# A change to a kernel

A Trainium2 kernel in Tile. Each change is traced through the code before it is run; then its result is given, and at the end why.

## The inputs

From the reference program:

~~~python
kernel_name = 'mk_macaron_d1_jaxref_r8_cac156'
_drawn_inputs = setup_inputs
def setup_inputs(seed: int=0):
    np.random.seed(seed)
    _w = jnp.asarray
    def _L0_attn_setup():
        import jax, jax.numpy as jnp
        import numpy as np
        B, M, D, H, K, V = (4, 256, 128, 16, 64, 64)
        key = jax.random.key(seed)
        ks = jax.random.split(key, 5)
        return {'x': jax.random.normal(ks[0], (B, M, D), dtype=jnp.float32), 'P_q': jax.random.normal(ks[1], (H, D, K), dtype=jnp.float32) * 0.02, 'P_k': jax.random.normal(ks[2], (H, D, K), dtype=jnp.float32) * 0.02, 'P_v': jax.random.normal(ks[3], (H, D, V), dtype=jnp.float32) * 0.02, 'P_o': jax.random.normal(ks[4], (H, D, V), dtype=jnp.float32) * 0.02}
    _L0_attn_in = _L0_attn_setup()
    def _L0_ffn_setup():
        import jax, jax.numpy as jnp
        import numpy as np
        B, S, H = (2, 256, 128)
        E, F, K = (64, 64, 8)
        G, TG = (8, 4)
        SCALE = 2.5
        F_SH = 64
        def _gate(x, gate_w, gate_bias):
            scores = jax.nn.sigmoid(x @ gate_w.T)
            sc = scores + gate_bias[None, :]
            T = x.shape[0]
            group_scores = jax.lax.top_k(sc.reshape(T, G, E // G), 2)[0].sum(-1)
            _, gidx = jax.lax.top_k(group_scores, TG)
            gmask = jnp.zeros((T, G), sc.dtype).at[jnp.arange(T)[:, None], gidx].set(1.0)
            smask = jnp.repeat(gmask, E // G, axis=1)
            masked = jnp.where(smask > 0, sc, -jnp.inf)
            _, tidx = jax.lax.top_k(masked, K)
            tw = jnp.take_along_axis(scores, tidx, axis=1)
            tw = tw / (tw.sum(-1, keepdims=True) + 1e-20)
            return (tidx, tw * SCALE)
        key = jax.random.key(seed)
        ks = jax.random.split(key, 9)
        def w(k, shape, fan_in):
            return jax.random.normal(k, shape, jnp.float32) / np.float32(np.sqrt(fan_in))
        return {'hidden_states': jax.random.normal(ks[0], (B, S, H), jnp.float32), 'gate_w': w(ks[1], (E, H), H), 'gate_bias': jax.random.normal(ks[2], (E,), jnp.float32) * 0.01, 'We_gate': w(ks[3], (E, H, F), H), 'We_up': w(ks[4], (E, H, F), H), 'We_down': w(ks[5], (E, F, H), F), 'Ws_gate': w(ks[6], (H, F_SH), H), 'Ws_up': w(ks[7], (H, F_SH), H), 'Ws_down': w(ks[8], (F_SH, H), F_SH)}
    _L0_ffn_in = _L0_ffn_setup()
    _d = {'L0_attn_x': _L0_attn_in['x'], 'L0_attn_P_q': _L0_attn_in['P_q'], 'L0_attn_P_k': _L0_attn_in['P_k'], 'L0_attn_P_v': _L0_attn_in['P_v'], 'L0_attn_P_o': _L0_attn_in['P_o'], 'L0_ffn_gate_w': _L0_ffn_in['gate_w'], 'L0_ffn_gate_bias': _L0_ffn_in['gate_bias'], 'L0_ffn_We_gate': _L0_ffn_in['We_gate'], 'L0_ffn_We_up': _L0_ffn_in['We_up'], 'L0_ffn_We_down': _L0_ffn_in['We_down'], 'L0_ffn_Ws_gate': _L0_ffn_in['Ws_gate'], 'L0_ffn_Ws_up': _L0_ffn_in['Ws_up'], 'L0_ffn_Ws_down': _L0_ffn_in['Ws_down']}
    _x0 = _d['L0_attn_x']
    _d['L0_attn_x'] = jax.random.normal(jax.random.fold_in(jax.random.key(seed), 1), (16, 256, 128), dtype=_x0.dtype)
    del _x0
    return _d
def setup_inputs(seed=0):
    import zlib
    import numpy as np
    out = dict(_drawn_inputs(seed))
    spreads = {}
    factors = {'L0_attn_P_q': 6.67, 'L0_attn_P_k': 8.0}
    for name, (base, spread) in spreads.items():
        noise = np.random.default_rng([zlib.crc32(name.encode()), seed]).standard_normal(out[name].shape)
        drawn = base * np.exp(spread * noise) if base else spread * noise
        out[name] = jnp.asarray(drawn.astype(out[name].dtype))
    for name, factor in factors.items():
        out[name] = (out[name] * factor).astype(out[name].dtype)
    return out
~~~

## The kernel

This version passes the check below.

~~~python
from contextlib import ExitStack
import concourse.bass as bass
import concourse.tile as tile
from concourse import mybir
from concourse.bass import ds
from concourse.bass_types import dram_disjoint_views
from concourse.masks import make_identity
from concourse._compat import with_exitstack
F32 = mybir.dt.float32
F16 = mybir.dt.float16
BF16 = mybir.dt.bfloat16
I32 = mybir.dt.int32
AF = mybir.ActivationFunctionType
ALU = mybir.AluOpType
AX = mybir.AxisListType
ENG = mybir.EngineType
PSUM = bass.MemoryType.PSUM
P = 128
D = 128
B = 16
H = 16
NE = 64
G = 8
EPG = 8
SCALE = 2.5
EPS = 1e-5
NT = 32
CHUNKS = ((4, 12, 16), (12, 16, 4))
SIZES = sorted(CHUNKS[0], reverse=True)
SLOT = tuple(tuple(SIZES.index(n) if SIZES.count(n) == 1 else SIZES.index(n) + c[:i].count(n) for i, n in enumerate(c)) for c in CHUNKS)
START = tuple(tuple(sum(c[:i]) for i in range(len(c))) for c in CHUNKS)
NC = len(SIZES)
CTM = SIZES[0]
WS = 16.0
YSC = 0.5 / (WS * WS)
BIG = 1.0e30
LAG = 4
NP = B * H // 2
PPB = H // 2
@with_exitstack
def kernel_body(
    ctx: ExitStack,
    tc: tile.TileContext,
    x_in: bass.AP,
    P_q: bass.AP,
    P_k: bass.AP,
    P_v: bass.AP,
    P_o: bass.AP,
    gate_w: bass.AP,
    gate_bias: bass.AP,
    We_gate: bass.AP,
    We_up: bass.AP,
    We_down: bass.AP,
    Ws_gate: bass.AP,
    Ws_up: bass.AP,
    Ws_down: bass.AP,
    out: bass.AP,
):
    nc = tc.nc
    V, S, PE, GP = nc.vector, nc.scalar, nc.tensor, nc.gpsimd
    ctx.enter_context(tc.manual_schedule(engines={ENG.PE, ENG.DVE, ENG.Activation, ENG.Pool, ENG.SP}))
    const = ctx.enter_context(tc.tile_pool(name="const", bufs=1))
    wk = ctx.enter_context(tc.tile_pool(name="wk", bufs=2))
    rt = ctx.enter_context(tc.tile_pool(name="rt", bufs=1))
    ps = ctx.enter_context(tc.tile_pool(name="ps", bufs=2, space=PSUM))
    PSB = {"A": 2, "B": 2, "C": 2, "D": 1, "E": 1}
    def pst(tag, shape, dt=F32):
        return ps.tile(shape, dt, tag=tag, name="ps" + tag, bufs=PSB[tag])
    hops, moves = [], []
    def advance(q, n):
        while n > 0 and q:
            if next(q[0], q) is q:
                q.pop(0)
            else:
                n -= 1
    def tick(nh, nm):
        advance(hops, nh)
        advance(moves, nm)
    def stagger(gens, gap):
        live, k = [], 0
        gens = list(gens)
        while gens or live:
            if gens and k % gap == 0:
                live.append(gens.pop(0))
            k += 1
            for g in list(live):
                if next(g, live) is live:
                    live.remove(g)
            yield
    X = const.tile([P, NT, D], F32, name="X")
    xv = x_in.rearrange("b (c p) d -> p (b c) d", p=P)
    ov = out.rearrange("b (c p) d -> p (b c) d", p=P)
    def load_x(a, b):
        nc.sync.dma_start(out=X[:, a:b, :], in_=xv[:, a:b, :])
    load_x(0, CHUNKS[0][0])
    gwf = const.tile([NE, D], F32, name="gwf")
    nc.sync.dma_start(out=gwf, in_=gate_w)
    idf = const.tile([P, P], F32, name="idf")
    make_identity(nc, idf)
    id16 = const.tile([P, P], F16, name="id16")
    V.tensor_copy(id16, idf)
    zrow = const.tile([P, 192], F32, name="zrow")
    GP.memset(zrow, 0.0)
    cmask = const.tile([P, 2 * P], F32, name="cmask")
    GP.memset(cmask[:, :P], 0.0)
    GP.affine_select(cmask[:, P:], zrow[:, :P], pattern=[[-1, P]], compare_op=ALU.is_ge, fill=-BIG, base=0, channel_multiplier=1)
    onef = wk.tile([P, P], F32, tag="xn", name="onef", bufs=4)
    GP.memset(onef, 1.0)
    ones16 = const.tile([P, P], F16, name="ones16")
    V.tensor_copy(ones16, onef)
    trf = wk.tile([P, P], F32, tag="xn", name="trf", bufs=4)
    GP.affine_select(trf, onef, pattern=[[1, P]], compare_op=ALU.is_gt, fill=0.0, base=0, channel_multiplier=-1)
    tri16 = const.tile([P, P], F16, name="tri16")
    V.tensor_copy(tri16, trf)
    th128 = const.tile([P, G, CTM], F32, name="th128")
    GP.iota(th128, pattern=[[0, G], [128, CTM]], base=0, channel_multiplier=0, allow_small_or_imprecise_dtypes=True)
    biasb = const.tile([P, NE], F32, name="biasb")
    XS = [nc.dram_tensor(f"xslots{c}", ((4 * n + 7) * P, 192), F32, kind="Internal").ap() for c, n in enumerate(SIZES)]
    YS = [nc.dram_tensor(f"yslots{c}", ((4 * n + 7) * P, D), F32, kind="Internal").ap() for c, n in enumerate(SIZES)]
    def clear_slots(c):
        nc.sync.dma_start(out=XS[c].rearrange("(p a) b -> p a b", p=P), in_=zrow.unsqueeze(1).to_broadcast([P, 4 * SIZES[c] + 7, 192]))
    XV = [dram_disjoint_views(XS[c][:, :], SIZES[c] * 4) for c in range(NC)]
    OG, OU, OD = 0, 1024, 2048
    WA = const.tile([P, G, 3072], F16, name="WA")
    WAd = WA[:, :, OD : OD + 1024].rearrange("p g (c t d) -> p g c t d", c=4, t=2)
    def split(dst_h, dst_l, src, scale=WS):
        S.activation(dst_h, src, AF.Copy, scale=scale)
        V.scalar_tensor_tensor(dst_l, src, scale, dst_h, ALU.mult, ALU.subtract)
    gw = const.tile([P, 2, NE], F16, name="gw")
    wsg = const.tile([P, 2, 128], F16, name="wsg")
    wsd = const.tile([P, 2, 128], F16, name="wsd")
    def load_router():
        st = wk.tile([P, 512], F32, tag="yg", name="wst", bufs=2)
        nc.sync.dma_start(out=st[:, 0:64], in_=Ws_gate)
        nc.sync.dma_start(out=st[:, 64:128], in_=Ws_up)
        nc.sync.dma_start(out=st[0:64, 128:256], in_=Ws_down)
        nc.sync.dma_start(out=st[64:128, 128:256], in_=Ws_down)
        nc.sync.dma_start(out=biasb, in_=gate_bias.rearrange("(a e) -> a e", a=1).to_broadcast([P, NE]))
        yield
        pt = pst("D", [P, 512])
        PE.transpose(pt[:, :NE], gwf, idf[:NE, :NE])
        split(gw[:, 0, :], gw[:, 1, :], pt[:, :NE])
        yield
        split(wsg[:, 0, :], wsg[:, 1, :], st[:, 0:128])
        yield
        split(wsd[:, 0, :], wsd[:, 1, :], st[:, 128:256])
    stages = ("yg", 2), ("xr", 4), ("ys", 4), ("s", 3), ("h", 3)
    stages = [t for k in range(4) for t in stages if k < t[1]]
    AHEAD = 8
    def staged(items):
        sts = []
        for k, (load, use) in enumerate(items):
            tag, bufs = stages[k % len(stages)]
            st = wk.tile([P, 512], F32, tag=tag, name="wst", bufs=bufs)
            load(st)
            sts.append((use, st))
            if len(sts) > AHEAD:
                use, st = sts.pop(0)
                use(st)
                yield
        for use, st in sts:
            use(st)
            yield
    def ffn_weights():
        down = We_down.rearrange("(g c t) f d -> t f g c d", g=G, c=4)
        def items(g):
            for o, w in ((OG, We_gate), (OU, We_up)):
                wv = w.rearrange("(g e) d f -> d g e f", g=G)[:, g]
                yield (lambda st, wv=wv: nc.sync.dma_start(out=st.rearrange("p (e f) -> p e f", e=EPG), in_=wv),
                       lambda st, o=o: split(WA[:, g, o : o + 512], WA[:, g, o + 512 : o + 1024], st))
            def load(st):
                for t in range(2):
                    nc.sync.dma_start(out=st[t * 64 : t * 64 + 64, :].rearrange("p (c d) -> p c d", c=4), in_=down[t, :, g])
            yield load, lambda st: split(WAd[:, g, :, 0, :], WAd[:, g, :, 1, :], st.rearrange("p (c d) -> p c d", c=4))
        return staged([i for g in range(G) for i in items(g)])
    wq = const.tile([P, 2, 1024], F16, name="wq")
    wkk = const.tile([P, 2, 1024], F16, name="wkk")
    wv_ = const.tile([P, 2, 1024], F16, name="wv_")
    wo = const.tile([P, 2, 8, 128], F16, name="wo")
    def attn_weights():
        def load(st, w, q):
            nc.sync.dma_start(out=st.rearrange("p (h k) -> p h k", h=8), in_=w.rearrange("h d k -> d h k")[:, q * 8 : q * 8 + 8, :])
        todo = [(w, dst, sc, q) for dst, w, sc in ((wq, P_q, WS), (wkk, P_k, WS), (wv_, P_v, 64.0), (wo, P_o, 64.0)) for q in range(2)]
        nxt = None
        for w, dst, sc, q in todo + [(None,) * 4]:
            if w is not None:
                st = wk.tile([P, 512], F32, tag="ob", name="wst", bufs=2)
                load(st, w, q)
            if nxt is not None:
                yield from nxt
            if w is None:
                return
            nxt = attn_split(st, dst, sc, q)
    def attn_split(st, dst, sc, q):
        if dst is wo:
            pt = pst("C", [P, 512])
            for j in range(4):
                PE.transpose(pt[:, j * 128 : j * 128 + 128], st[:, j * 128 : j * 128 + 128], idf)
            split(wo[:, 0, q * 4 : q * 4 + 4, :].rearrange("p a b -> p (a b)"), wo[:, 1, q * 4 : q * 4 + 4, :].rearrange("p a b -> p (a b)"), pt, sc)
        else:
            split(dst[:, 0, q * 512 : q * 512 + 512], dst[:, 1, q * 512 : q * 512 + 512], st, sc)
        yield
    def ln_stats(t0, n, tag, res):
        st = wk.tile([P, n, 6], F32, tag="lb", name="bn", bufs=2)
        mv = wk.tile([P, n, 2], F32, tag=tag + "m", name="mv", bufs=2)
        rs = wk.tile([P, n], F32, tag=tag + "r", name="rs", bufs=2)
        res.extend((mv, rs))
        for i in range(n):
            V.bn_stats(st[:, i, :], X[:, t0 + i, :])
            V.bn_aggr(mv[:, i, :], st[:, i, :])
            if i % 4 == 3:
                yield
        w = wk.tile([P, 4, n], F32, tag="lw", name="lw", bufs=1)
        v, yi, a, b = (w[:, k, :] for k in range(4))
        V.tensor_scalar(v, mv[:, :, 1], EPS, None, ALU.add)
        V.tensor_scalar(yi.bitcast(I32), v.bitcast(I32), 1, None, ALU.logical_shift_right)
        V.tensor_scalar(rs.bitcast(I32), yi.bitcast(I32), -1.0, float(0x5F3759DF), ALU.mult, ALU.add)
        for _ in range(3):
            V.tensor_mul(a, rs, rs)
            V.scalar_tensor_tensor(b, a, -0.5, v, ALU.mult, ALU.mult)
            V.scalar_tensor_tensor(rs, b, 1.5, rs, ALU.add, ALU.mult)
    def normalize(items, mv, rs, tag="xn", bufs=4):
        xns = []
        for t, i, _, _ in items:
            xn = wk.tile([P, D], F32, tag=tag, name="xn", bufs=bufs)
            V.tensor_scalar(xn, X[:, t, :], mv[:, i, 0:1], rs[:, i : i + 1], ALU.subtract, ALU.mult)
            xns.append(xn)
        yield
        for (t, i, h, l), xn in zip(items, xns):
            S.copy(h, xn)
            GP.tensor_sub(l, xn, h)
    def tokens(t0, a, n, r16, mv, rs, th, tag, exp):
        yield from normalize([(t0 + i, i, r16[:, i, 0:128], r16[:, i, 128:256]) for i in range(a, a + n)], mv, rs)
        yield
        yield
        pt = pst(tag, [P, n, 2, 128], F16)
        for i in range(n):
            for k in range(2):
                PE.transpose(pt[:, i, k, :], r16[:, a + i, k * 128 : k * 128 + 128], id16)
        xT = wk.tile([P, n, 2, 128], F16, tag="t1", name="xTr", bufs=3)
        S.copy(xT, pt)
        yield
        pl = pst(tag, [P, n, NE])
        for i in range(n):
            PE.matmul(pl[:, i, :], xT[:, i, 0, :], gw[:, 0, :], start=True, stop=False)
            PE.matmul(pl[:, i, :], xT[:, i, 1, :], gw[:, 0, :], start=False, stop=False)
            PE.matmul(pl[:, i, :], xT[:, i, 0, :], gw[:, 1, :], start=False, stop=True)
        S.activation(th, pl, AF.Tanh, scale=0.5 / WS)
        yield
        pg = pst(tag, [P, n, 128])
        for i in range(n):
            PE.matmul(pg[:, i, :], xT[:, i, 0, :], wsg[:, 0, :], start=True, stop=False)
            PE.matmul(pg[:, i, :], xT[:, i, 1, :], wsg[:, 0, :], start=False, stop=False)
            PE.matmul(pg[:, i, :], xT[:, i, 0, :], wsg[:, 1, :], start=False, stop=True)
        s = wk.tile([P, n, 64], F32, tag="ss", name="ss", bufs=1)
        hm = wk.tile([P, n, 64], F32, tag="sh", name="sh", bufs=1)
        if exp:
            S.activation(s, pg[:, :, 0:64], AF.Tanh, scale=0.5 / WS)
            V.scalar_tensor_tensor(s, s, 1.0, pg[:, :, 0:64], ALU.add, ALU.mult)
            V.scalar_tensor_tensor(hm, s, 0.5 / WS, pg[:, :, 64:128], ALU.mult, ALU.mult)
        else:
            S.activation(s, pg[:, :, 0:64], AF.Silu, scale=1.0 / WS)
            V.tensor_mul(hm, pg[:, :, 64:128], s)
        yield
        ph = pst(tag, [P, 2, 128])
        for j in range(n // 2):
            PE.transpose(ph[:, j, :], hm[:, 2 * j : 2 * j + 2, :].rearrange("p a b -> p (a b)"), idf)
        hh = wk.tile([P, 2, 128], F16, tag="shh", name="shh", bufs=1)
        hl = wk.tile([P, 2, 128], F16, tag="shl", name="shl", bufs=1)
        S.copy(hh[:, : n // 2], ph[:, : n // 2])
        V.tensor_sub(hl[:, : n // 2], ph[:, : n // 2], hh[:, : n // 2])
        yield
        for k in range(2):
            r = slice(64 * k, 64 * k + 64)
            py = pst(tag, [P, n // 2, 128])
            for j in range(n // 2):
                PE.matmul(py[:, j, :], hh[r, j, :], wsd[r, 0, :], start=True, stop=False)
                PE.matmul(py[:, j, :], hl[r, j, :], wsd[r, 0, :], start=False, stop=False)
                PE.matmul(py[:, j, :], hh[r, j, :], wsd[r, 1, :], start=False, stop=True)
            xs = X[:, t0 + a + k : t0 + a + n : 2, :]
            V.scalar_tensor_tensor(xs, py, YSC, xs, ALU.mult, ALU.add)
            yield
    def choose(th, HT, rows, sel):
        N = HT * G
        sg = th
        V.tensor_scalar(sg, th, 0.5, 0.5, ALU.mult, ALU.add)
        sc = rt.tile([P, N, EPG], F32, tag="r2", name="sc")
        sc3 = sc.rearrange("p (t g) e -> p t (g e)", t=HT)
        V.tensor_tensor(sc3, sg, biasb.unsqueeze(1).to_broadcast([P, HT, NE]), ALU.add)
        yield
        mm = rt.tile([P, 2, N, 4], F32, tag="r17", name="mm")
        mx, mn = mm[:, 0], mm[:, 1]
        V.tensor_tensor(mx, sc[:, :, 0:4], sc[:, :, 4:8], ALU.max)
        V.tensor_tensor(mn, sc[:, :, 0:4], sc[:, :, 4:8], ALU.min)
        mq = rt.tile([P, 4, N, 2], F32, tag="r0", name="mq")
        m2, n2, l2 = mq[:, 0], mq[:, 1], mq[:, 2]
        V.tensor_tensor(m2, mx[:, :, 0:2], mx[:, :, 2:4], ALU.max)
        V.tensor_tensor(n2, mx[:, :, 0:2], mx[:, :, 2:4], ALU.min)
        yield
        V.tensor_tensor(l2, mn[:, :, 0:2], mn[:, :, 2:4], ALU.max)
        V.tensor_tensor(l2, l2, n2, ALU.max)
        m1 = rt.tile([P, N], F32, tag="r8", name="m1")
        n1 = rt.tile([P, N], F32, tag="r9", name="n1")
        V.tensor_tensor(m1, m2[:, :, 0], m2[:, :, 1], ALU.max)
        V.tensor_tensor(n1, m2[:, :, 0], m2[:, :, 1], ALU.min)
        l1 = rt.tile([P, N], F32, tag="r10", name="l1")
        V.tensor_tensor(l1, l2[:, :, 0], l2[:, :, 1], ALU.max)
        V.tensor_tensor(l1, l1, n1, ALU.max)
        gs = rt.tile([P, HT, G], F32, tag="r11", name="gs")
        V.tensor_tensor(gs.rearrange("p t g -> p (t g)"), m1, l1, ALU.add)
        yield
        g8 = rt.tile([P, HT, G], F32, tag="r12", name="g8")
        for t in range(HT):
            V.max(g8[:, t, :], gs[:, t, :])
        V.memset(g8[:, :, 4:8], -2.0 * BIG)
        yield
        gr = rt.tile([P, HT, G], F32, tag="r13", name="gr")
        for t in range(HT):
            V.match_replace(gr[:, t, :], g8[:, t, :], gs[:, t, :], -BIG)
        yield
        gbig = rt.tile([P, N], F32, tag="r10", name="gbig")
        self = sel.rearrange("p t g -> p (t g)")
        V.tensor_scalar(self, gr.rearrange("p t g -> p (t g)"), -0.5 * BIG, None, ALU.is_lt)
        V.tensor_scalar(gbig, self, 2.0 * BIG, -BIG, ALU.mult, ALU.add)
        mk = rt.tile([P, N, EPG], F32, tag="r0", name="mk")
        V.tensor_tensor(mk, sc, gbig.unsqueeze(2).to_broadcast([P, N, EPG]), ALU.min)
        mk3 = mk.rearrange("p (t g) e -> p t (g e)", t=HT)
        yield
        e8 = rt.tile([P, HT, 8], F32, tag="r9", name="e8")
        mr = rt.tile([P, HT, NE], F32, tag="r17", name="mr")
        for t in range(HT):
            V.max(e8[:, t, :], mk3[:, t, :])
            V.match_replace(mr[:, t, :], e8[:, t, :], mk3[:, t, :], -2.0 * BIG)
            if t % 4 == 3:
                yield
        V.scalar_tensor_tensor(mr, mr, -1.5 * BIG, sg, ALU.is_lt, ALU.mult)
        ws = rt.tile([P, HT], F32, tag="r18", name="ws")
        V.tensor_reduce(ws, mr, AX.X, ALU.add)
        yield
        V.tensor_scalar(ws, ws, 1e-20, None, ALU.add)
        V.reciprocal(ws, ws)
        V.tensor_scalar(ws, ws, SCALE, None, ALU.mult)
        V.tensor_tensor(rows, mr, ws.unsqueeze(2).to_broadcast([P, HT, NE]), ALU.mult)
        yield
    def route(c, f, res, tags, gap, exp):
        t0, CT, xc = START[f][c], CHUNKS[f][c], SLOT[f][c]
        ST = 4 * CT + 7
        rows = rt.tile([P, CT, 192], F32, tag=f"rows{xc}", name="rows", bufs=1)
        r16 = rows[:, :, 0:128].bitcast(F16)
        stats = []
        yield from ln_stats(t0, CT, "lf", stats)
        mv, rs = stats
        sel = rt.tile([P, CT, G], F16, tag="r15", name="sel")
        parts = [(ho, min(8, CT - ho)) for ho in range(0, CT, 8)]
        ths = {}
        def group(k, a, n):
            ho, HT = parts[a // 8]
            if a == ho:
                ths[ho] = rt.tile([P, HT, NE], F32, tag="th", name="th", bufs=2)
            return tokens(t0, a, n, r16, mv, rs, ths[ho][:, a - ho : a - ho + n, :], tags[k % len(tags)], exp)
        def choices():
            for ho, HT in parts:
                while seen[0] < ho + HT:
                    yield
                yield from choose(ths[ho], HT, rows[:, ho : ho + HT, 128:192], sel[:, ho : ho + HT, :])
        seen = [0]
        def counted(k, a, n):
            yield from group(k, a, n)
            seen[0] = a + n
        ch = choices()
        more = True
        for _ in stagger([counted(k, a, min(4, CT - a)) for k, a in enumerate(range(0, CT, 4))], gap):
            more = more and next(ch, ch) is not ch
            yield
        if more:
            yield from ch
        cum = rt.tile([P, CT + 1, G], F16, tag="r19", name="cum")
        V.memset(cum[:, 0, :], 0.0)
        for t in range(CT):
            V.tensor_tensor(cum[:, t + 1, :], cum[:, t, :], sel[:, t, :], ALU.add)
        yield
        pr = pst(tags[0], [P, (CT + 1) * G])
        PE.matmul(pr[:, : CT * G], ones16, cum[:, :CT, :].rearrange("p t g -> p (t g)"), start=True, stop=False)
        PE.matmul(pr[:, : CT * G], tri16, sel.rearrange("p t g -> p (t g)"), start=False, stop=True)
        PE.matmul(pr[:, CT * G :], ones16, cum[:, CT, :], start=True, stop=True)
        rank = rt.tile([P, CT + 1, G], F32, tag="r20", name="rank")
        S.copy(rank.rearrange("p t g -> p (t g)"), pr)
        iotile = rt.tile([P, ST, G - 1], F32, tag="r17", name="iotile")
        GP.iota(iotile, pattern=[[1, ST], [0, G - 1]], base=0, channel_multiplier=0, allow_small_or_imprecise_dtypes=True)
        yield
        tg = rt.tile([P, G, CT], F32, tag="r11", name="tg")
        V.tensor_tensor(tg, rank[:, CT, :].unsqueeze(2).to_broadcast([P, G, CT]), th128[:, :, :CT], ALU.is_gt)
        end = rt.tile([P, 4, G], F32, tag="r22", name="end")
        V.tensor_reduce(end[:, 0, :], tg, AX.X, ALU.add)
        for k, d in enumerate((1, 2, 4)):
            V.tensor_copy(end[:, k + 1, :d], end[:, k, :d])
            V.tensor_tensor(end[:, k + 1, d:], end[:, k, d:], end[:, k, : G - d], ALU.add)
        base = rt.tile([P, G], F32, tag="r23", name="base")
        V.memset(base[:, 0:1], 1.0)
        V.tensor_scalar(base[:, 1:G], end[:, 3, 0 : G - 1], 128.0, 1.0, ALU.mult, ALU.add)
        sl = rt.tile([P, CT, G], F32, tag="r13", name="sl")
        V.tensor_tensor(sl, rank[:, :CT, :], base.unsqueeze(1).to_broadcast([P, CT, G]), ALU.add)
        V.tensor_tensor(sl, sl, sel, ALU.mult)
        yield
        s8 = rt.tile([P, CT, G], F32, tag="r12", name="s8")
        for t in range(CT):
            V.max(s8[:, t, :], sl[:, t, :])
        ix = rt.tile([P, CT, 4], I32, tag="ix", name="ix", bufs=4)
        V.tensor_scalar(ix, s8[:, :, 0:4], -1.0, None, ALU.add)
        moves.append(scatter(rows, ix, XV[xc], CT, (f, c)))
        yield
        tgf = rt.tile([P, ST, G - 1], F32, tag="r2", name="tgf")
        V.tensor_tensor(tgf, iotile, end[:, 3, 0 : G - 1].unsqueeze(1).to_broadcast([P, ST, G - 1]), ALU.is_ge)
        tgs = rt.tile([P, ST], F32, tag="r8", name="tgs")
        V.tensor_reduce(tgs, tgf, AX.X, ALU.add)
        gid = rt.tile([P, ST + 1], I32, tag="gid", name="gid", bufs=3)
        V.memset(gid[:, ST:], 0)
        V.tensor_copy(gid[:, :ST], tgs)
        res.extend((ix, gid))
        yield
    gone = {}
    def scatter(rows, ix, xv, CT, key):
        for t in range(CT):
            for k in range(4):
                GP.indirect_dma_start(
                    out=xv[t * 4 + k],
                    out_offset=bass.IndirectOffsetOnAxis(ap=ix[:, t, k : k + 1], axis=0),
                    in_=rows[:, t, :],
                    in_offset=None,
                )
                if t == CT - 1 and k == 3:
                    gone[key] = True
                yield
    def load_ids(gid, t4):
        got = []
        for e in (ENG.PE, ENG.SP):
            _, v = nc.values_load_multi_w_load_instructions(
                gid[0:1, t4 : t4 + 4], engines=[e], min_val=0, max_val=G - 1,
                skip_runtime_bounds_check_because="a group's index by construction")
            got.append(v)
        return got
    def experts(f, start, done, after):
        tiles = [(c, t) for c, n in enumerate(CHUNKS[f]) for t in range(4 * n + 7)]
        NTL = len(tiles)
        blk, st = {}, {}
        def fetch(k):
            c, t = tiles[k]
            xsv = XS[SLOT[f][c]].rearrange("(t p) w -> p t w", p=P)
            n = min(4, 4 * CHUNKS[f][c] + 7 - t)
            gv, gs_ = load_ids(start(c), t)
            xr = wk.tile([P, 4, 128], F32, tag="xr", name="xr", bufs=4)
            nc.sync.dma_start(out=xr[:, :n, :], in_=xsv[:, t : t + n, 0:128])
            cw = wk.tile([P, 4, EPG], F32, tag="cw", name="cw", bufs=3)
            for q in range(n):
                nc.sync.dma_start(out=cw[:, q, :], in_=xsv[:, t + q, ds(gs_[q] * EPG + 128, EPG)])
            ys = wk.tile([P, 4, 128], F32, tag="ys", name="ys", bufs=4)
            blk[c, t // 4] = (gv, xr, cw, ys)
        def block(k):
            c, t = tiles[k]
            return blk[c, t // 4], t % 4
        def W(k, o, w):
            (gv, _, _, _), i = block(k)
            return WA[:, ds(gv[i], 1), o : o + w].rearrange("p a b -> p (a b)")
        def turn(k):
            (_, xr, _, _), i = block(k)
            xb = xr[:, i, :].bitcast(F16)
            tp = pst("D", [P, 2, 128], F16)
            for q in range(2):
                PE.transpose(tp[:, q, :], xb[:, q * 128 : q * 128 + 128], id16)
            xT = wk.tile([P, 2, 128], F16, tag="xT", name="xT", bufs=3)
            S.copy(xT, tp)
            st["x", k] = xT
        def gate_up(k):
            xT = st.pop(("x", k))
            (_, _, cw, _), i = block(k)
            pg = pst("A", [P, 512])
            pu = pst("B", [P, 512])
            for o, pp in ((OG, pg), (OU, pu)):
                PE.matmul(pp, xT[:, 0, :], W(k, o, 512), start=True, stop=False)
                PE.matmul(pp, xT[:, 0, :], W(k, o + 512, 512), start=False, stop=False)
                PE.matmul(pp, xT[:, 1, :], W(k, o, 512), start=False, stop=True)
            s = wk.tile([P, 512], F32, tag="s", name="s", bufs=3)
            S.activation(s, pg, AF.Silu, scale=1.0 / WS)
            t1 = wk.tile([P, EPG, 64], F32, tag="t1", name="t1", bufs=3)
            V.tensor_mul(t1.rearrange("p a b -> p (a b)"), pu, s)
            h = wk.tile([P, EPG, 64], F32, tag="h", name="h", bufs=3)
            V.tensor_tensor(h, t1, cw[:, i, :].unsqueeze(2).to_broadcast([P, EPG, 64]), ALU.mult)
            st["h", k] = h.rearrange("p a b -> p (a b)")
        def down(k, u):
            if u >= 0:
                hh, hl = st.pop(("hT", u))
                py = pst("E", [P, 256])
                for q in range(4):
                    PE.matmul(py, hh[:, q, :], W(u, OD + q * 256, 256), start=q == 0, stop=False)
            if k < NTL:
                hf = st.pop(("h", k))
                ph = pst("C", [P, 4, 128])
            for q in range(4):
                if k < NTL:
                    PE.transpose(ph[:, q, :], hf[:, q * 128 : q * 128 + 128], idf)
                if u >= 0:
                    PE.matmul(py[:, 0:128], hl[:, q, :], W(u, OD + q * 256, 128), start=False, stop=q == 3)
            if u >= 0:
                (_, _, _, ys), i = block(u)
                yl = wk.tile([P, 128], F32, tag="yl", name="yl", bufs=2)
                S.activation(yl, py[:, 128:256], AF.Copy, scale=YSC)
                V.scalar_tensor_tensor(ys[:, i, :], py[:, 0:128], YSC, yl, ALU.mult, ALU.add)
            if k < NTL:
                hh = wk.tile([P, 4, 128], F16, tag="hh", name="hh", bufs=3)
                hl = wk.tile([P, 4, 128], F16, tag="hl", name="hl", bufs=3)
                S.copy(hh, ph)
                V.tensor_sub(hl, ph, hh)
                st["hT", k] = (hh, hl)
            if u >= 0:
                c, n = tiles[u]
                last = 4 * CHUNKS[f][c] + 6
                if i == 3 or n == last:
                    ysv = YS[SLOT[f][c]].rearrange("(t p) w -> p t w", p=P)
                    nc.sync.dma_start(out=ysv[:, n - i : n + 1, :], in_=ys[:, : i + 1, :])
                if n == last:
                    done(c)
        for i in range(-4, NTL + LAG + 1):
            if 2 <= i <= NTL + 1:
                gate_up(i - 2)
            if 0 <= i + 4 < NTL and tiles[i + 4][1] % 4 == 0:
                fetch(i + 4)
            if i >= LAG:
                down(i - LAG, i - LAG - 1)
            if 0 <= i < NTL:
                turn(i)
            if i >= 0:
                after(i, i - NTL)
    def combine(c, f, ix, eng):
        got = []
        def add():
            t, yg = got.pop()
            eng.tensor_add(yg[:, 0:2, :], yg[:, 0:2, :], yg[:, 2:4, :])
            eng.tensor_add(yg[:, 0, :], yg[:, 0, :], yg[:, 1, :])
            xs = X[:, START[f][c] + t, :]
            eng.tensor_add(xs, xs, yg[:, 0, :])
            if f:
                nc.sync.dma_start(out=ov[:, START[f][c] + t, :], in_=xs)
        for t in range(CHUNKS[f][c]):
            yg = wk.tile([P, 4, 128], F32, tag="yg", name="yg", bufs=2)
            for k in range(4):
                GP.indirect_dma_start(
                    out=yg[:, k, :],
                    out_offset=None,
                    in_=YS[SLOT[f][c]][:, :],
                    in_offset=bass.IndirectOffsetOnAxis(ap=ix[:, t, k : k + 1], axis=0),
                )
                yield
            if got:
                add()
            got.append((t, yg))
        add()
    vones = []
    for i in range(2):
        vt = const.tile([P, 2, H, 65], F16, name=f"vh{i}")
        V.memset(vt[:, :, :, 64:65], 1.0)
        vones.append(vt)
    QS = 1.0 / (8.0 * WS * WS)
    seq, pair = {}, {}
    astats = {}
    def prelude(b):
        if b % 4 == 0:
            astats[b // 4] = []
            yield from ln_stats(2 * b, 8, "la", astats[b // 4])
            yield
        xa = wk.tile([P, 2, 2, 128], F16, tag="xa", name="xa", bufs=1)
        j = 2 * (b % 4)
        yield from normalize([(2 * b + i, j + i, xa[:, 0, i, :], xa[:, 1, i, :]) for i in range(2)], *astats[b // 4], tag="xp", bufs=2)
        yield
        yield
        pt = pst("E", [P, 4, 128], F16)
        for k in range(2):
            for i in range(2):
                PE.transpose(pt[:, 2 * k + i, :], xa[:, k, i, :], id16)
        xT = wk.tile([P, 2, 256], F16, tag="xTa", name="xTa")
        S.copy(xT.rearrange("p a b -> p (a b)"), pt.rearrange("p a b -> p (a b)"))
        seq[b, "x"] = xT
    def values(b, n, j):
        xT = seq[b, "x"]
        seq[b, n, j] = vl = wk.tile([P, 8, 64], F16, tag="vl", name="vl", bufs=6)
        pv = pst("E", [P, 8, 64])
        pvf = pv.rearrange("p a b -> p (a b)")
        xh, xl = xT[:, 0, n * 128 : n * 128 + 128], xT[:, 1, n * 128 : n * 128 + 128]
        js = slice(j * 512, j * 512 + 512)
        PE.matmul(pvf, xh, wv_[:, 0, js], start=True, stop=False)
        PE.matmul(pvf, xh, wv_[:, 1, js], start=False, stop=False)
        PE.matmul(pvf, xl, wv_[:, 0, js], start=False, stop=True)
        a = vones[b % 2][:, n, j * 8 : j * 8 + 8, 0:64]
        S.copy(a, pv)
        V.tensor_sub(vl, pv, a)
    def queries(p):
        b, hp = divmod(p, PPB)
        xT = seq[b, "x"]
        pq = pst("A", [P, 2, 256])
        hs = slice(hp * 128, hp * 128 + 128)
        for k, w in enumerate((wq, wkk)):
            PE.matmul(pq[:, k, :], w[:, 0, hs], xT[:, 0, :], start=True, stop=False)
            PE.matmul(pq[:, k, :], w[:, 0, hs], xT[:, 1, :], start=False, stop=False)
            PE.matmul(pq[:, k, :], w[:, 1, hs], xT[:, 0, :], start=False, stop=True)
        qh = wk.tile([P, 2, 256], F16, tag="hh", name="qh", bufs=3)
        ql = wk.tile([P, 2, 256], F16, tag="hl", name="ql", bufs=3)
        S.copy(qh, pq)
        V.tensor_sub(ql, pq, qh)
        pair[p, "q"] = qh, ql
    def weigh(p):
        qh, ql = pair.pop((p, "q"))
        pls = [pst("B", [P, 384]) for _ in range(2)]
        for m in range(2):
            ms, ns = slice(m * 128, m * 128 + 128), slice(0, 128 + m * 128)
            for n, (qa, ka) in enumerate(((qh, qh), (qh, ql), (ql, qh))):
                for j in range(2):
                    r = slice(64 * j, 64 * j + 64)
                    o = pls[j][:, 0:128] if m == 0 else pls[j][:, 128:384]
                    PE.matmul(o, qa[r, 0, ms], ka[r, 1, ns], start=n == 0, stop=n == 2)
        prs = []
        for j in range(2):
            lg = wk.tile([P, 384], F32, tag="t1", name="lg", bufs=3)
            nb = wk.tile([P, 2], F32, tag="nb", name="nb", bufs=4)
            pr = wk.tile([P, 384], F32, tag=("s", "h")[j], name="pr", bufs=3)
            for m in range(2):
                o = slice(0, 128) if m == 0 else slice(128, 384)
                V.tensor_tensor_reduce(
                    lg[:, o], pls[j][:, o], cmask[:, 128 - m * 128 :], -QS, BIG, ALU.add, ALU.min, nb[:, m : m + 1])
                S.activation(pr[:, o], lg[:, o], AF.Exp, bias=nb[:, m : m + 1], scale=-1.0)
            prs.append(pr)
        pair[p, "p"] = prs
    def turn_weights(p):
        prs = pair.pop((p, "p"))
        phs = []
        for j in range(2):
            pT = pst("C", [P, 384])
            for k in range(3):
                PE.transpose(pT[:, k * 128 : k * 128 + 128], prs[j][:, k * 128 : k * 128 + 128], idf)
            ph = wk.tile([P, 384], F16, tag="ph", name="ph", bufs=4)
            pL = wk.tile([P, 384], F16, tag="pL", name="pL", bufs=4)
            S.copy(ph, pT)
            V.tensor_sub(pL, pT, ph)
            phs.append((ph, pL))
        pair[p, "t"] = phs
    def average(p):
        b, hp = divmod(p, PPB)
        phs = pair.pop((p, "t"))
        vh, vl = vones[b % 2], [seq[b, n, hp // 4] for n in range(2)]
        po = pst("D", [P, 2, 2, 65])
        for j in range(2):
            h = hp * 2 + j
            ph, pL = phs[j]
            for m in range(2):
                for n in range(m + 1):
                    cs = slice((m + n) * 128, (m + n) * 128 + 128)
                    PE.matmul(po[:, m, j, :], ph[:, cs], vh[:, n, h, :], start=n == 0, stop=False)
                    PE.matmul(po[:, m, j, 0:64], ph[:, cs], vl[n][:, h % 8, :], start=False, stop=False)
                    PE.matmul(po[:, m, j, :], pL[:, cs], vh[:, n, h, :], start=False, stop=n == m)
        if hp % 2 == 0:
            seq[b, "ob", hp // 2] = wk.tile([P, 2, 2, 2, 64], F32, tag="ob", name="ob", bufs=2)
        rc = wk.tile([P, 2, 2], F32, tag="rc", name="rc", bufs=2)
        V.reciprocal(rc, po[:, :, :, 64])
        V.tensor_tensor(seq[b, "ob", hp // 2][:, hp % 2], po[:, :, :, 0:64], rc.unsqueeze(3).to_broadcast([P, 2, 2, 64]), ALU.mult)
    def turn_out(p):
        b, hp = divmod(p, PPB)
        if hp == 1:
            seq[b, "oh"] = [wk.tile([P, 8, 128], F16, tag="xr", name="oh", bufs=4) for _ in range(2)]
            seq[b, "ol"] = [wk.tile([P, 8, 128], F16, tag="ys", name="ol", bufs=4) for _ in range(2)]
        pt = pst("A", [P, 2, 2, 128])
        for m in range(2):
            for k in range(2):
                PE.transpose(pt[:, m, k, :], seq[b, "ob", hp // 2][:, k, m].rearrange("p a b -> p (a b)"), idf)
        for m in range(2):
            oh, ol = (seq[b, k][m][:, hp - 1 : hp + 1, :] for k in ("oh", "ol"))
            S.copy(oh, pt[:, m])
            V.tensor_sub(ol, pt[:, m], oh)
    def project(b, m):
        oh, ol = seq[b, "oh"][m], seq[b, "ol"][m]
        py = pst("E", [P, 128])
        for k in range(8):
            PE.matmul(py, oh[:, k, :], wo[:, 0, k, :], start=k == 0, stop=False)
            PE.matmul(py, oh[:, k, :], wo[:, 1, k, :], start=False, stop=False)
            PE.matmul(py, ol[:, k, :], wo[:, 0, k, :], start=False, stop=k == 7)
        xs = X[:, 2 * b + m, :]
        V.scalar_tensor_tensor(xs, py, 1.0 / 4096.0, xs, ALU.mult, ALU.add)
        finished(2 * b + m + 1)
    ALAST = NP + 7
    pre = []
    def attention_step(i):
        def on(lag, odd=False):
            p = i - lag
            return 0 <= p < NP and (not odd or p % 2)
        b = i // PPB + 1
        if b < B and i % PPB == (1 if b % 4 else 0):
            pre.append(prelude(b))
        if on(4):
            average(i - 4)
        if on(3):
            turn_weights(i - 3)
        if on(0):
            queries(i)
        if on(0) and i % PPB < 4:
            values(i // PPB, i % 2, i % PPB // 2)
        for m in range(2):
            if on(6 + m) and (i - 6 - m) % PPB == PPB - 1:
                project((i - 6 - m) // PPB, m)
        if on(5, True):
            turn_out(i - 5)
        if on(1):
            weigh(i - 1)
        advance(pre, 1)
    res = [[[] for _ in SIZES] for _ in range(2)]
    def finished(n):
        for c in range(NC):
            if n == START[1][c] + CHUNKS[1][c]:
                tags, gap, exp = (("E",), 6, True) if c == 0 else (("C", "B"), 3, False)
                hops.append(route(c, 1, res[1][c], tags, gap, exp))
    def begin():
        hops.append(prelude(0))
        yield
    def ffn(f, after):
        def start(c):
            while not res[f][c]:
                advance(hops, 1)
            while moves and (f, c) not in gone:
                advance(moves, 1)
            return res[f][c][1]
        def done(c):
            moves.append(combine(c, f, res[f][c][0], V if f and c == NC - 1 else GP))
            if not f and c == 1:
                moves.append(begin())
        experts(f, start, done, after)
    lr, w = load_router(), ffn_weights()
    next(lr)
    load_x(CHUNKS[0][0], 16)
    clear_slots(SLOT[0][0])
    ra = route(0, 0, res[0][0], ("C", "B"), 3, False)
    rb = route(1, 0, res[0][1], ("A", "E"), 3, False)
    END = object()
    k = 0
    while ra or lr or w or rb:
        if lr and next(lr, END) is END:
            lr = None
        if ra and next(ra, END) is END:
            ra = None
        if k >= 8 and w and next(w, END) is END:
            w = None
            for c in range(1, NC):
                clear_slots(SLOT[0][c])
            load_x(16, NT)
        if k >= 12 and rb and next(rb, END) is END:
            rb = None
        k += 1
        if ra is None:
            advance(moves, 2)
    hops.append(route(2, 0, res[0][2], ("C", "B"), 3, False))
    hops.append(attn_weights())
    def after0(i, over):
        if over >= 0:
            attention_step(over)
            tick(1, 3)
        else:
            tick(1, 2)
    ffn(0, after0)
    def after1(i, over):
        if over < 0:
            a = i + AT
            if a < ALAST + 1:
                attention_step(a)
            tick(1, 2)
    AT = NP
    for i in range(LAG + 1, NP):
        attention_step(i)
        tick(1, 3)
    ffn(1, after1)
    advance(moves, 1 << 20)
_INS = ['L0_attn_x', 'L0_attn_P_q', 'L0_attn_P_k', 'L0_attn_P_v', 'L0_attn_P_o', 'L0_ffn_gate_w', 'L0_ffn_gate_bias',
        'L0_ffn_We_gate', 'L0_ffn_We_up', 'L0_ffn_We_down', 'L0_ffn_Ws_gate', 'L0_ffn_Ws_up', 'L0_ffn_Ws_down']
_OUTS = [((16, 256, 128), 'float32')]
def kernel(**inputs):
    import numpy as _np
    import concourse.bacc as _bacc
    import concourse.tile as _tile
    from concourse import mybir as _mybir
    from concourse.bass_utils import run_bass_kernel_spmd as _run
    nc = _bacc.Bacc("TRN2", target_bir_lowering=False, num_devices=1)
    arrays, args = {}, []
    for name in _INS:
        a = _np.ascontiguousarray(inputs[name])
        arrays[f"in_{name}_dram"] = a
        args.append(nc.dram_tensor(f"in_{name}_dram", a.shape, _mybir.dt.from_np(a.dtype), kind="ExternalInput").ap())
    for i, (shape, dtype) in enumerate(_OUTS):
        dt = _mybir.dt.from_np(_np.dtype(dtype))
        args.append(nc.dram_tensor(f"out_{i}_dram", shape, dt, kind="ExternalOutput").ap())
    with _tile.TileContext(nc) as tc:
        kernel_body(tc, *args)
    r = _run(nc, [arrays], core_ids=[0])
    got = tuple(r.results[0][f"out_{i}_dram"] for i in range(len(_OUTS)))
    return got[0]
~~~

## The check

Each version is built for the chip and then run in the instruction-level simulator with its race detector on. The run must end, and the outputs must be finite and agree with the reference within bounds. A version can fail by a data race, a semaphore race, a deadlock, NaN or inf, wrong values, a read of memory that it has not written, or a refusal by the build. The simulator fills memory that was never written with NaN and refuses most reads of bytes that still belong to an earlier tile. Tile gives a tile its slot at its first write; tiles of one tag take their slots in the order in which the code first writes them, while other ready work may be reordered; a deadlock over slots is found when the kernel is built.

## Change 1, to the kernel above

~~~diff
--- before.py
+++ after.py
@@ -99,6 +99,8 @@
     make_identity(nc, idf)
     id16 = const.tile([P, P], F16, name="id16")
     V.tensor_copy(id16, idf)
+    neg16 = const.tile([P, P], F16, name="neg16")
+    V.tensor_scalar(neg16, idf, -1.0, None, ALU.mult)
     zrow = const.tile([P, 192], F32, name="zrow")
     GP.memset(zrow, 0.0)
     cmask = const.tile([P, 2 * P], F32, name="cmask")
@@ -582,7 +584,7 @@
     def values(b, n, j):
         xT = seq[b, "x"]
         seq[b, n, j] = vl = wk.tile([P, 8, 64], F16, tag="vl", name="vl", bufs=6)
-        pv = pst("E", [P, 8, 64])
+        pv = pst("E" if b and n == 0 else "A", [P, 8, 64])
         pvf = pv.rearrange("p a b -> p (a b)")
         xh, xl = xT[:, 0, n * 128 : n * 128 + 128], xT[:, 1, n * 128 : n * 128 + 128]
         js = slice(j * 512, j * 512 + 512)
@@ -591,7 +593,11 @@
         PE.matmul(pvf, xl, wv_[:, 0, js], start=False, stop=True)
         a = vones[b % 2][:, n, j * 8 : j * 8 + 8, 0:64]
         S.copy(a, pv)
-        V.tensor_sub(vl, pv, a)
+        pair["v"] = pv, a, vl
+    def values_rest():
+        pv, a, vl = pair.pop("v")
+        PE.matmul(pv, neg16, a, start=False, stop=True, skip_group_check=True)
+        S.copy(vl, pv)
     def queries(p):
         b, hp = divmod(p, PPB)
         xT = seq[b, "x"]
@@ -606,7 +612,7 @@
         S.copy(qh, pq)
         V.tensor_sub(ql, pq, qh)
         pair[p, "q"] = qh, ql
-    def weigh(p):
+    def scores(p):
         qh, ql = pair.pop((p, "q"))
         pls = [pst("B", [P, 384]) for _ in range(2)]
         for m in range(2):
@@ -616,15 +622,22 @@
                     r = slice(64 * j, 64 * j + 64)
                     o = pls[j][:, 0:128] if m == 0 else pls[j][:, 128:384]
                     PE.matmul(o, qa[r, 0, ms], ka[r, 1, ns], start=n == 0, stop=n == 2)
-        prs = []
+        lgs = []
         for j in range(2):
             lg = wk.tile([P, 384], F32, tag="t1", name="lg", bufs=3)
-            nb = wk.tile([P, 2], F32, tag="nb", name="nb", bufs=4)
-            pr = wk.tile([P, 384], F32, tag=("s", "h")[j], name="pr", bufs=3)
+            nb = wk.tile([P, 2], F32, tag="nb", name="nb", bufs=6)
             for m in range(2):
                 o = slice(0, 128) if m == 0 else slice(128, 384)
                 V.tensor_tensor_reduce(
                     lg[:, o], pls[j][:, o], cmask[:, 128 - m * 128 :], -QS, BIG, ALU.add, ALU.min, nb[:, m : m + 1])
+            lgs.append((lg, nb))
+        pair[p, "l"] = lgs
+    def exponents(p):
+        prs = []
+        for j, (lg, nb) in enumerate(pair.pop((p, "l"))):
+            pr = wk.tile([P, 384], F32, tag=("s", "h")[j], name="pr", bufs=3)
+            for m in range(2):
+                o = slice(0, 128) if m == 0 else slice(128, 384)
                 S.activation(pr[:, o], lg[:, o], AF.Exp, bias=nb[:, m : m + 1], scale=-1.0)
             prs.append(pr)
         pair[p, "p"] = prs
@@ -669,10 +682,11 @@
         for m in range(2):
             for k in range(2):
                 PE.transpose(pt[:, m, k, :], seq[b, "ob", hp // 2][:, k, m].rearrange("p a b -> p (a b)"), idf)
+        oh, ol = ([t[:, hp - 1 : hp + 1, :] for t in seq[b, k]] for k in ("oh", "ol"))
         for m in range(2):
-            oh, ol = (seq[b, k][m][:, hp - 1 : hp + 1, :] for k in ("oh", "ol"))
-            S.copy(oh, pt[:, m])
-            V.tensor_sub(ol, pt[:, m], oh)
+            S.copy(oh[m], pt[:, m])
+        for m in range(2):
+            V.tensor_sub(ol[m], pt[:, m], oh[m])
     def project(b, m):
         oh, ol = seq[b, "oh"][m], seq[b, "ol"][m]
         py = pst("E", [P, 128])
@@ -696,17 +710,22 @@
             average(i - 4)
         if on(3):
             turn_weights(i - 3)
+        if "v" in pair:
+            values_rest()
         if on(0):
             queries(i)
+        advance(hops, 1)
+        if on(5, True):
+            turn_out(i - 5)
+        if on(2):
+            exponents(i - 2)
+        if on(1):
+            scores(i - 1)
         if on(0) and i % PPB < 4:
             values(i // PPB, i % 2, i % PPB // 2)
         for m in range(2):
             if on(6 + m) and (i - 6 - m) % PPB == PPB - 1:
                 project((i - 6 - m) // PPB, m)
-        if on(5, True):
-            turn_out(i - 5)
-        if on(1):
-            weigh(i - 1)
         advance(pre, 1)
     res = [[[] for _ in SIZES] for _ in range(2)]
     def finished(n):
@@ -757,7 +776,7 @@
     def after0(i, over):
         if over >= 0:
             attention_step(over)
-            tick(1, 3)
+            tick(0, 3)
         else:
             tick(1, 2)
     ffn(0, after0)
@@ -766,11 +785,11 @@
             a = i + AT
             if a < ALAST + 1:
                 attention_step(a)
-            tick(1, 2)
+            tick(a > ALAST, 2)
     AT = NP
     for i in range(LAG + 1, NP):
         attention_step(i)
-        tick(1, 3)
+        tick(0, 3)
     ffn(1, after1)
     advance(moves, 1 << 20)
 _INS = ['L0_attn_x', 'L0_attn_P_q', 'L0_attn_P_k', 'L0_attn_P_v', 'L0_attn_P_o', 'L0_ffn_gate_w', 'L0_ffn_gate_bias',
~~~

### Trace

1. The hunks in order.
- `neg16`: a new [128,128] F16 const tile, 256 B per partition.
- `values`: `pv` moves from tag E (1 bank) to A (2 banks), except when `b and n == 0`. The DVE subtract goes, and `pair["v"]` carries `pv, a, vl`.
- `values_rest`: new. One matmul with `start=False` into `pv`, then an ACT copy into `vl`.
- `weigh`: split into `scores` (tags B, t1, nb) and `exponents` (tags s, h). `nb` bufs go from 4 to 6.
- `turn_out`: both ACT copies now precede both DVE subtracts.
- `attention_step`: reordered, and it now advances `hops` itself.
- The three ticks: hops set to 0, 0, and `a > ALAST`.

2. `neg16` and space. DVE writes `neg16` from `idf` after `make_identity(nc, idf)`. The diagonal is -1, which is exact in F16.
Per-partition bytes of the new version:
- const: X 16384, WA 49152, wq/wkk/wv_/wo 16384, vh 8320, the small tiles 5632, and `neg16` 256. Sum 96128.
- wk: about 75300 (xr and ys 8192 each; s, h, t1 and vl 6144 each; yg and ob 4096 each; hh, hl, ph and pL 3072 each; the rest small). Padding `nb` to 32 B × 6 brings it near 75460.
- rt: about 40320, of which rows are 24576.
The total is near 211,910. The Trainium skill's SBUF page gives about 208 KiB usable, or 212,992. About 1 KB remains, so it fits, narrowly.

3. Is the `values_rest` matmul legal? The stationary operand is F16 [128,128]. The moving operand `a` is F16 [128, 8, 64] with head step 65. The output is [128, 8, 64] F32, 512 columns, one full bank. Shapes agree dim by dim, and all operands start at partition 0. `skip_group_check` is a builder argument whose definition is not printed.

4. Does it accumulate rather than overwrite? The first group matmul into `pvf` has `start=True`, and it and the later ones set the bits over all 512 columns. The Trainium skill's PSUM page says a matmul without the first flag adds where the bit is set, and that an ACT read or write leaves the bits alone. The result is pv - a, the same residual as before.

5. Can a tile of the same tag be issued on PE between `values` at step i and `values_rest` at step i+1? With E's single bank that would be a deadlock, because PE would wait for a release that sits behind it.
- E is used when i%8 is 0 or 2 and b ≥ 1.
- `project` needs (i-6-m)%8 == 7, so i%8 is 5 or 6. It misses.
- `prelude` with b%4 nonzero is appended at i%8 = 1 and advanced at steps 1, 2, 3, 4. Its E transposes come at 4. With b%4 == 0 it starts at 0, spends three advances on statistics, and reaches the transposes on its seventh, at i%8 = 6. Both miss.
- Routing hops of chunk 0 use E. `advance(hops, 1)` stands after `values_rest()` and before `values`, and the loop's tick is now `tick(0, 3)`. This closes the route case.
- For b = 0, `down` uses E in the overlap iterations, but there `pv` is in A.

6. Tag A has two banks.
- Step 0 (i = NTL): queries takes one, `pv` the other.
- i = NTL+1: `gate_up(NTL-1)` allocates A before `values_rest`. It takes the bank of queries(0), whose copy and subtract are already issued. Next, `values_rest` frees `pv`, and queries(1) follows.
- Step 9 (odd): queries, then `pv` in A. At step 10 `values_rest` precedes queries and `turn_out`.
- Last values at step 123, rest at 124. Nothing is pending when `ffn(1)` starts.

7. `vl` has 6 buffers. Batch b's tiles are written at steps 8b+1 to 8b+4. `average(8b)` at 8b+4 reads the two j=0 tiles, written at 8b+1 and 8b+2. The j=1 tiles are first read at 8b+8. The old j=1 pair lives until 8b+11, and `average` precedes `values_rest` there, so at most 6 are live.

8. t1 (3 buffers) across the split. After `scores(i-1)` two `lg` are live. The next step's hop may write `xTr` into the third slot, which `exponents(i-2)` or an older `xTr` freed. `exponents(i-1)` then frees both before `scores(i)` takes two. `xTr` lives over three hops, and the smallest gap is 3, so only one is live. In `ffn(1)`, `gate_up` begins at i = 2, after exponents(127) at i = 1. No cycle arises.

9. nb: each `scores` takes two, freed a step later; 6 suffice. s and h: `pr` is written at p+2 and read at p+3, a shorter life. At i = NTL+2, h(NTL-1) is live, h(NTL-2) is released by `down`, and `pr` finds a slot.

10. `turn_out` now precedes `project`. At step 8b+14 it allocates the next batch's two `oh` and two `ol` while `project(b, 1)` still reads the old ones: 4 live of 4. Batch b-1 finished at 8b+6. The key `seq[b, ...]` keeps the batches apart.
Could ACT's second copy and DVE's first subtract read bank `pt` together? They share a tile, and Tile serializes a same-bank pair of engines within one tensor, so the reads are ordered.

11. Hop counts. A route appended by `project` now starts one step later. Chunk 0 becomes ready at step 54, leaving more than 70 steps, and `start(c)` drains any remainder. In `after1`, steps a ≤ 135 advance hops inside the step, and `tick(a > ALAST, 2)` takes over at 136. `a` is bound in the same branch. The prelude's steps and the moves' rates stay, so the X additions keep their code order.

12. Weighing. No failure was reached. The riskiest access is the late accumulation into a `pv` held across a step. It closes by `values_rest()` standing before `queries(i)` and `advance(hops, 1)`, together with the E/A choice. What remains open is the thin SBUF margin and the builder's unprinted treatment of the flag. The forecast is a pass.

Verdict before the run: it passes the check (chance of passing: 84 in 100).

### Result

The version passed the check.

## Why change 1 passed

A near version deadlocked:

~~~text
DeadlockException: Deadlock detected!
Tile psE_9144 (needed by I-9145, InstMatmult from kernel.py::496) is waiting for a slot of tag 'E' of pool 'ps' (bufs=1); all of that tag's slots are held by psE_9125.
If the tiles on a line above must be live at the same time, raise bufs= for their tag or give some of them another tag.
  line 804, in kernel: with _tile.TileContext(nc) as tc:
~~~

From that version to this one (the hunks that bear on the fault; 4 others are left out):

~~~diff
--- before.py
+++ after.py
@@ -585,5 +585,5 @@
         xT = seq[b, "x"]
         seq[b, n, j] = vl = wk.tile([P, 8, 64], F16, tag="vl", name="vl", bufs=6)
-        pv = pst("E", [P, 8, 64])
+        pv = pst("E" if b and n == 0 else "A", [P, 8, 64])
         pvf = pv.rearrange("p a b -> p (a b)")
         xh, xl = xT[:, 0, n * 128 : n * 128 + 128], xT[:, 1, n * 128 : n * 128 + 128]
~~~

The tightest place is `pv`. It stays open from `values` at one step until `values_rest` at the next, while tag E has one bank (`"E": 1`). PE runs in code order under `manual_schedule`, so with `pv` in E any E tile first written between those two calls waits for a release that lies behind it.

In the overlap, `attention_step(0)` runs at the end of iteration i = NTL. The next iteration reaches `down` before its own `attention_step`, and there `py = pst("E", [P, 256])` is written for each pending u.

With `pv = pst("E", [P, 8, 64])` that is a cycle. The message names a matmul waiting for tag E with `bufs=1`, held by `psE_9125`. Counting lines puts that matmul at `down`'s first `py` product, and the holder is likely batch 0's `pv`.

`"E" if b and n == 0 else "A"` sends all of batch 0 to A, which has two banks. `gate_up(NTL-1)` then takes the bank that `queries(0)` gave up. For b ≥ 1 no `down` runs before `values_rest`, and the E route hops stand between `values_rest()` and `values`.

The rule, that one tag's tiles wait for its slots in code order, comes from the check's text and the message.

On a chip. No chip run of this version is shown, and a pass in the simulator leaves that open.

The trace in hindsight. The forecast was right. Step 5 decided it: "For b = 0, `down` uses E in the overlap iterations, but there `pv` is in A", which is where the near version stopped.

Step 10 is false in "4 live of 4". At step 8b+14 `project(b, 0)` has already run, at 8b+13, so one old `oh` and two new ones are live: 3 of 4 in xr, and likewise 3 of 4 in ys for `ol`.

The byte sums of step 2 recount to the same totals. Step 3 left `skip_group_check` open because its definition is not printed. The pass settles, for the build and the simulator only, that the flag is accepted and that the space fits.

To carry over. When a PSUM tile is kept open from one software-pipeline step to the next, list every allocation of its tag on the in-order PE stream between the two calls, including code from an overlapping phase such as `down`.
